# A change to a kernel

A Trainium2 kernel in raw Bass. Each change is traced through the code before it is run; then its result is given, and at the end why.

## The inputs

From the reference program:

~~~python
kernel_name = 'mk_prb_d1_jaxref_r8_616b84'
~~~

The reference program's inputs, by name, type and shape:

~~~text
L0_attn_x: float32 [4, 512, 128]
L0_attn_w_qkv: float32 [384, 128]
L0_attn_w_proj: float32 [128, 128]
L0_attn_b_proj: float32 [128]
L0_attn_rel_bias_table: float32 [32, 16]
L0_ffn_q_nw: float32 [255, 128]
L0_ffn_q_nb: float32 [255]
L0_ffn_q_w1: float32 [256, 128, 16]
L0_ffn_q_b1: float32 [256, 16]
L0_ffn_q_w2: float32 [256, 16, 128]
L0_ffn_q_b2: float32 [256, 128]
L0_ffn_k_nw: float32 [255, 128]
L0_ffn_k_nb: float32 [255]
L0_ffn_k_w1: float32 [256, 128, 16]
L0_ffn_k_b1: float32 [256, 16]
L0_ffn_k_w2: float32 [256, 16, 128]
L0_ffn_k_b2: float32 [256, 128]
L0_ffn_v_nw: float32 [255, 128]
L0_ffn_v_nb: float32 [255]
L0_ffn_v_w1: float32 [256, 128, 16]
L0_ffn_v_b1: float32 [256, 16]
L0_ffn_v_w2: float32 [256, 16, 128]
L0_ffn_v_b2: float32 [256, 128]
L0_ffn_f_nw: float32 [255, 128]
L0_ffn_f_nb: float32 [255]
L0_ffn_f_w1: float32 [256, 128, 16]
L0_ffn_f_b1: float32 [256, 16]
L0_ffn_f_w2: float32 [256, 16, 128]
L0_ffn_f_b2: float32 [256, 128]
~~~

## The kernel

This version passes the check below. Parts that the changes do not touch are left out, as marked.

~~~python
from contextlib import ExitStack
import concourse.bass as bass
from concourse import mybir
F32 = mybir.dt.float32
F32R = mybir.dt.float32r
BF16 = mybir.dt.bfloat16
I32 = mybir.dt.int32
ALU = mybir.AluOpType
ACT = mybir.ActivationFunctionType
X = mybir.AxisListType.X
P = 128
NB, NS = 4, 512
KT = NS // P
NT = NB * KT
H, D = 16, 8
HG = 4
HR = P // HG
NG = H // HG
BUCKETS = 32
SAT = 92
WIN = P + 2 * SAT
STRIP = 2 * NS - P
LEAVES, LW, NODES = 256, 16, 256
LB = P // LW
BLK = LEAVES // LB
TILES = NT + BLK
GT = 4
LOGIT_BANKS = ((2, 3), (4, 5))
PATH_BANKS = (6, 7)
CELL = LEAVES // 8 + 1
CHUNKS = 4
GROUPS = TILES // GT
NTREE = 3
TF = 3
ROW = P + 1
WROW = 2 * P + 1
U = HG * KT
LAG = 4
SLOTS = U + LAG
EARLY = 2
WEIGH_AT = 6
EPS_LN, EPS_SD = 1e-5, 1e-5
LOWEST = -3.0e38
C_ID, C_LQ, C_LK, C_HEAD, C_ONE, C_LEAF, C_B8, C_T, C_REV, C_N = 0, 128, 129, 130, 134, 138, 139, 171, 172, 300
CREDIT = {"ks": 1, "km": 1, "max": 2, "acc": 1, "osb": 1, "pv": 8, "p2": 17, "ot": 1, "pr": 1, "at": 1, "ex": 2,
          "yl": 1, "hr": 1, "hh": 1, "hm": 1, "mk": 1, "yy": 1, "st": 16}
STEPS = NB * NG
STAGE_AT = {"x": 0, "h": 2, "m": 3, "y": 5}
EVERY = 4
TREES_FROM, QK_FROM, ATT_FROM, ROUTE_FROM, F_FROM = -16, 131, 139, 174, 226
ATT_PE, ATT_DVE, ATT_ACT = {"s": 0, "p": 2, "o": 3}, {"s": 0, "o": 3}, {"s": 1, "p": 2}
def slot_of(n, at):
    return n * SLOTS + at
def stages(slot_):
    found = []
    for what, d in STAGE_AT.items():
        for first, start, count in ((0, TREES_FROM, NTREE * GROUPS), (NTREE * GROUPS, F_FROM, GROUPS)):
            k, rest = divmod(slot_ - start - d, EVERY)
            if rest == 0 and 0 <= k < count:
                found.append((what, first + k))
    return found
def qk_at(slot_):
    t = slot_ - QK_FROM
    return [t] if 0 <= t < 2 * NB else []
def attend(delays, slot_):
    return [(k, i) for i in range(NT) for k, d in reversed(delays.items()) if ATT_FROM + 2 * i + d == slot_]
def window(kt):
    return max(0, P * kt - SAT), min(NS, P * kt + P + SAT)
def backward(a):
    (step, n), (one, cols) = a.ap
    return bass.AP(tensor=a.tensor, offset=a.offset + one * (cols - 1), ap=[[step, n], [-one, cols]])
def build(nc, x, wq, wk, wv, wp, bp, table, onehot, cf, cb, nw, nb, wl, b2, out):
    bias_hi = nc.dram_tensor("bias_hi", [H, 2 * NS], F32).ap()
    bias_lo = nc.dram_tensor("bias_lo", [H, 2 * NS], F32).ap()
    bias_bf = nc.dram_tensor("bias_bf", [H, 2 * NS], BF16).ap()
    xs = [nc.dram_tensor(f"xs{t}", [TILES * P, ROW], F32).ap() for t in range(2)]
    ys = [nc.dram_tensor(f"ys{t}", [TILES * P, P], F32).ap() for t in range(NTREE)]
    ctx = ExitStack()
    with ctx:
        def sb(name, shape, dt=F32):
            return ctx.enter_context(nc.sbuf_tensor(name, shape, dt))
        xnT = sb("xnT", [P, NB * NS])
# ... lines 83 to 85 left out
        qs = sb("qs", [P, 2, NS], F32R)
        km = sb("km", [P, 2, HG, NS], F32R)
        ks = sb("ks", [P, NS])
        pt = sb("pt", [P, 2, HG, NS])
        osb = sb("osb", [P, NS])
        v_all = sb("v_all", [P, NT, P])
# ... lines 92 to 99 left out
        wq_s = sb("wq_s", [P, NG, P])
        wk_s = sb("wk_s", [P, NG, P])
# ... lines 102 to 109 left out
        lkc = sb("lkc", [P, 1])
        fc = sb("fc", [P, 2, H])
        fb = sb("fb", [P, 3, H], BF16)
        kl = sb("kl", [P, NG, P], BF16)
        kr = sb("kr", [P, NS], BF16)
        hmask = sb("hmask", [P, HG])
# ... lines 116 to 131 left out
        sm = sb("sm", [P, 5, BLK])
        flat = lambda a: a.rearrange("p a b -> p (a b)")
        t1, t2, t3 = flat(pt[:, 0]), flat(pt[:, 1]), flat(yt[:, 0])
        xn2T = flat(yt[:, 1])
        nodes = flat(v_all[:])
        path_bf = b_pT[:].bitcast(BF16)
        paths = path_bf[:, 0:2 * LEAVES].rearrange("p (h l) -> p h l", h=2)
        blks = path_bf[:, 2 * LEAVES:2 * LEAVES + 2 * (BLK + 2)].rearrange("p (h l) -> p h l", h=2)
        bitsT = flat(yt[:, 2]).bitcast(BF16).rearrange("p (h t) -> p h t", h=2)
        leafT = flat(yt[:, 0]).bitcast(BF16).rearrange("p (h t) -> p h t", h=2)
        nw_f, nb_f = flat(xTs[:])[:, 0:NODES], flat(xTs[:])[:, NODES:2 * NODES]
        yT, bits_f, work_f = flat(yt[:, 0]), flat(yt[:, 1]), flat(yt[:, 2])
        tok = lambda a: a.rearrange("p (t c) -> p t c", c=P)
        f_hi = km[0:H, 0, 0:2].rearrange("p a b -> p (a b)")
        f_lo = km[0:H, 0, 2:4].rearrange("p a b -> p (a b)")
        f_bf = attT[0:H, :].bitcast(BF16)
        bpb = att[:, 0, :]
        tab_s = osb[0:BUCKETS, 0:H]
        nb_rows = osb[0:2 * (NTREE + 1), P:2 * P]
        qT = [flat(t[:]) for t in (xTs, hr, hm, yl)]
        kT = wt[:].rearrange("p a b c -> p (a b c)")
        b_ex = [xl[:].rearrange("p a b c -> p (a b c)")[:, i * NS:(i + 1) * NS] for i in range(2)]
        ps = ctx.enter_context(nc.psum_tensor("ps", [P, 8, NS], F32))
        OB, WB = 4, 6
        BB = {"x": 5, "h": 5, "m": 7, "y": 7}
        FB = (BB["x"], BB["m"])
        VB = (2, 3, 4, 5)
        XB = (4, 5, 0, 1)
        PJ = (1, 0)
        bank = lambda i: ps[:, i, :]
        S = {n: ctx.enter_context(nc.semaphore(n)) for n in (
            "d_ew0 d_ew1 d_ew2 d_ew3 d_x d_c d_w d_u d_b d_f d_z d_n d_sc tc pa oh hb pop nbt d_nb z_mx pl tab_in d_far aug lkc mxc "
            "sl tick rt_in rt_out ones ln_m ln_r ln_sub ln_sq ln_out xT_ps xT_sb xnT_sb tab_ps tab_sb v_ps v_sb lg bit oh5 rk rt id wsc "
            "proj p1 mt p2 pv ot at pr h ex osb ats vr qs ks km max qs2 rc norm acc "
            "lx0 lx1 lw0 lw1 st xT xTs hh hr mk hm yy yl d_nf yT_ps yT_sb "
            "g_y g_v0 g_v1 g_v2 g_v3 g_b g_o0 g_o1 g_o2 g_o3 t_ps t_sb s_ps s_mx s_ex pT_ps pT_sb o_ps y_sb y_add dv d_out").split()}
        LX, LW_ = (S["lx0"], S["lx1"]), (S["lw0"], S["lw1"])
        block = ctx.enter_context(nc.Block())
        @block.sync
        def _(sp):
            for n, k in CREDIT.items():
                sp.sem_inc(S[n], k)
# ... lines 174 to 176 left out
            for i, t in enumerate((xTs, hr)):
                sp.dma_start(flat(t[0:BUCKETS]), onehot[:, i * NS:(i + 1) * NS]).then_inc(S["d_f"], 16)
            sp.dma_start(tab_s, table).then_inc(S["d_f"], 16)
            sp.dma_start(nb_rows, bass.AP(tensor=nb.tensor, offset=0, ap=[[P, 2 * (NTREE + 1)], [1, P]])).then_inc(S["d_nb"], 16)
            for i, bucket in enumerate((BUCKETS // 2 - 1, BUCKETS - 1)):
                sp.dma_start(far[:, i, :], bass.AP(tensor=table.tensor, offset=bucket * H, ap=[[0, P], [1, H]])
                             ).then_inc(S["d_far"], 16)
            sp.dma_start(bpb, bass.AP(tensor=bp.tensor, offset=0, ap=[[0, P], [1, P]])).then_inc(S["d_w"], 16)
            for dst, src in ((wv_s, wv), (wp_s, wp), (wq_s, wq), (wk_s, wk)):
                sp.dma_start(dst[:], src).then_inc(S["d_w"], 16)
            sp.dma_start(nodes[:, 0:NTREE * NODES].rearrange("p (a n) -> p a n", n=NODES), nw[:, 0:NTREE, :]).then_inc(S["d_n"], 16)
            sp.wait_ge(S["z_mx"], 1)
            n = 3
            zeros = flat(mx[:])[:, 0:n * ROW].unsqueeze(1).to_broadcast([P, TILES // n, n * ROW])
            for t in range(2):
                sp.dma_start(xs[t].rearrange("(p a r) c -> p a (r c)", p=P, r=n),
                             zeros).then_inc(S["d_z"], 16)
            sp.wait_ge(S["tab_sb"], 3)
            sp.dma_start(bias_hi, f_hi.bitcast(F32)).then_inc(S["d_b"], 16)
            sp.dma_start(bias_lo, f_lo.bitcast(F32)).then_inc(S["d_b"], 16)
            sp.dma_start(bias_bf, f_bf).then_inc(S["d_b"], 16)
            sp.wait_ge(S["d_b"], 48)
            for dst, tab in ((u_hi, bias_hi), (u_lo, bias_lo)):
                sp.dma_start(dst[:].bitcast(F32), bass.AP(tensor=tab.tensor, offset=NS - P - SAT,
# ... lines 201 to 203 left out
            def rows(n):
                t, m = divmod(n, GROUPS)
                sp.dma_start(xl[:, n % 2], xs[t % 2][m * GT * P:(m + 1) * GT * P, :].rearrange("(t p) c -> p t c", p=P)
                             ).then_inc(LX[n % 2], 16)
            def blocks(n):
                return [sp.value_load(ew[0:1, n * GT + k:n * GT + k + 1], min_val=0, max_val=4 * BLK - 1) for k in range(GT)]
            def weights(block_of, par):
                for k, e in enumerate(block_of):
                    sp.dma_start(wt[:, par, k, :], wl[bass.ds(e, 1), :, :].rearrange("a p c -> p (a c)")).then_inc(LW_[par], 16)
# ... lines 213 to 255 left out
        def _(pool):
            pool.memset(flat(mx[:]), 0.0).then_inc(S["z_mx"], 1)
            pool.memset(xr[:, :, P:ROW], 0.0).then_inc(S["ones"], 1)
            pool.memset(v_aug[:].rearrange("p a b c d -> p (a b c d)"), 1.0).then_inc(S["ones"], 1)
            done = [0]
            def settle(ins):
                done[0] += 1
                ins.then_inc(S["pl"], 1)
                pool.wait_ge(S["pl"], done[0])
            G = nc.gpsimd
            def far_rows():
# ... lines 267 to 282 left out
                settle(G.tensor_tensor(lkc[:], lkc[:], rowm[:, 29:30], ALU.subtract))
                G.tensor_tensor(lkc[:], lkc[:], rowm[:, 30:31], ALU.subtract).then_inc(S["lkc"], 1)
                settle(G.memset(hmask[:], 0.0))
                for j in range(HG):
# ... lines 287 to 295 left out
                pool.sem_inc(S["aug"], 1)
# ... lines 297 to 325 left out
            def left_rows():
                settle(G.memset(left[:].rearrange("p a b -> p (a b)"), -1.0))
                settle(G.affine_select(left[:], left[:], [[-P, KT], [P, KT - 1]], ALU.is_ge, 0.0,
                                       base=P - SAT - 1, channel_multiplier=-1))
                pool.wait_ge(S["d_z"], 32)
                for k in range(2 * HG):
                    c = HR * (k // 2) + 25 + 3 * (k % 2)
                    G.tensor_copy(mx[:, :, c:c + 3], left[:]).then_inc(S["mxc"], 1)
            def scatter(t):
                pool.wait_ge(S["sl"], t + 1)
                if t >= 2:
                    pool.wait_ge(S["mk"], GROUPS * (t - 1) + CREDIT["mk"])
                settle(G.tensor_copy(xr[:, :, P], part_of[:, t, :]))
                for k in range(NT):
                    pool.indirect_dma_start(out=xs[t % 2][:, :], out_offset=bass.IndirectOffsetOnAxis(ap=slot[:, t, k:k + 1], axis=0),
                                            in_=xr[:, k, :], in_offset=None).then_inc(S["d_sc"], 16)
                pool.wait_ge(S["d_sc"], 16 * NT * (t + 1))
            def fetch(dst, src, idx, op, done):
                pool.indirect_dma_start(out=dst, out_offset=None, in_=src[:, :],
                                        in_offset=bass.IndirectOffsetOnAxis(ap=idx, axis=0), compute_op=op).then_inc(done, 16)
            def gather_b2(t):
                for k in range(NT):
                    fetch(yt[:, t, k, :], b2, leaf[:, t, k:k + 1], ALU.bypass, S["g_b"])
            def gather(t):
                pool.wait_ge(S["g_b"], 16 * NT * (t + 1))
                pool.wait_ge(S["st"], 16 * GROUPS * (t + 1) + CREDIT["st"])
                for k in range(NT):
                    fetch(yt[:, t, k, :], ys[t], slot[:, t, k:k + 1], ALU.add, S["g_y"] if t < 2 else S[f"g_v{k // KT}"])
                if t < 2:
                    pool.wait_ge(S["g_y"], 16 * NT * (t + 1))
# ... lines 356 to 360 left out
            far_rows()
            pool.wait_ge(S["d_w"], 16 * 5)
            pool.wait_ge(S["ln_sub"], 1)
            pool.wait_ge(S["ln_sq"], 1)
            nc.gpsimd.tensor_tensor(acc[:], acc[:], bpb.unsqueeze(1).to_broadcast([P, NT, P]), ALU.add).then_inc(S["wsc"], 1)
            left_rows()
            scatter(0)
# ... lines 368 to 389 left out
        def _(dve):
            V = nc.vector
            count = [0]
            def then(ins):
                count[0] += 1
                ins.then_inc(S["dv"], 1)
                dve.wait_ge(S["dv"], count[0])
            col = lambda c, n=1: cst[:, c:c + n]
            lg_bank = lambda k: bank(k).rearrange("p (t n) -> p t n", n=NODES)
            HT = NT // 2
            rev = ps[0:H, WB:WB + 2, :]
            two = lambda a: a.rearrange("p (a b) -> p a b", a=2)
            def table_high():
                dve.wait_ge(S["tab_ps"], 1)
                V.tensor_copy(two(f_hi), rev).then_inc(S["tab_sb"], 1)
            def table_low():
                dve.wait_ge(S["tab_sb"], 1)
                V.tensor_tensor(two(f_lo), rev, two(f_hi).bitcast(F32), ALU.subtract).then_inc(S["tab_sb"], 1)
                V.tensor_copy(two(f_bf), rev).then_inc(S["tab_sb"], 1)
            def inverse_root(k, nth):
                v, r, e = st[:, k, :], st[:, 6, :], st[:, 7, :]
                dve.wait_ge(S["rt_in"], nth)
                dve.wait_ge(S["rt_out"], nth)
                then(V.reciprocal(r, st[:, 5, :]))
                then(V.tensor_tensor(e, r, r, ALU.mult))
                then(V.tensor_tensor(e, e, v, ALU.mult))
                then(V.tensor_scalar(e, e, -0.5, 1.5, ALU.mult, ALU.add))
                then(V.tensor_tensor(v, r, e, ALU.mult))
# ... lines 418 to 458 left out
            for k in range(4):
                dve.wait_ge(S["xT_ps"], k + 1)
                V.tensor_copy(xnT[:, k * NS:(k + 1) * NS], bank(k)).then_inc(S["xnT_sb"], 1)
            table_low()
            dve.wait_ge(S["d_w"], 16 * 5)
            dve.wait_ge(S["d_c"], 32)
            V.tensor_copy(rev_r[:], col(C_REV, P)).then_inc(S["wsc"], 1)
            V.tensor_scalar(wq_s[:], wq_s[:], float(D) ** -0.5, None, ALU.mult).then_inc(S["wsc"], 1)
            dve.wait_ge(S["ones"], 2)
            def decide(t, nbv, bits, work, where):
# ... lines 469 to 509 left out
            def ranked(t, work, rank):
                here = work.bitcast(BF16)[:, 30 * NT:62 * NT].rearrange("p (t n) -> p t n", n=BLK)
                dve.wait_ge(S["rk"], t + 1)
                c = lambda i, n=BLK: sm[:, i, 0:n]
                then(V.tensor_scalar(whole[:], ps[:, rank[1], 0:BLK], float(P - 1), None, ALU.add))
                then(V.tensor_scalar(whole[:], whole[:], -P, None, ALU.bitwise_and))
                then(V.tensor_copy(c(0), whole[:]))
                yield
                V.memset(c(2), 1.0)
                then(V.memset(c(3), 0.0))
                then(V.tensor_tensor_scan(c(3), c(2), c(0), 0.0, ALU.mult, ALU.add))
                then(V.tensor_tensor(c(1), c(3), c(0), ALU.subtract))
                rows = work[:, 32 * NT:64 * NT].rearrange("p (t n) -> p t n", n=BLK)
                V.tensor_tensor(rows, bank(rank[0]).rearrange("p (t n) -> p t n", n=BLK),
                                c(1).unsqueeze(1).to_broadcast([P, NT, BLK]), ALU.add).then_inc(S["rt"], 1)
                dve.wait_ge(S["rt"], t + 1)
                yield
                then(V.tensor_tensor(rows, rows, here, ALU.mult))
                then(V.tensor_reduce(st[:, 5, :], rows, X, ALU.add))
                V.tensor_copy(slot[:, t, :], st[:, 5, :]).then_inc(S["sl"], 1)
                then(V.tensor_scalar(c(2), c(3), col(C_T), None, ALU.is_le))
                then(V.tensor_reduce(sm[:, 4, 0:1], c(2), X, ALU.add))
                then(V.tensor_scalar(ewc[:, t:t + 1], sm[:, 4, 0:1], float(BLK - 1), float(BLK * t), ALU.min, ALU.add))
                dve.sem_inc(S["id"], 1)
            def bits_of(i):
                t, c = divmod(i, CHUNKS)
                for h in range(2):
                    dve.wait_ge(S["lg"], 2 * i + h + 1)
                    V.tensor_scalar(bitsT[:, h, c * NS:(c + 1) * NS], bank(LOGIT_BANKS[i % 2][h]), nbT[:, t, h:h + 1], None,
                                    ALU.is_gt).then_inc(S["bit"], 1)
            def places(t, work):
                cells = ps[:, 0:2, 0:NT // 2 * CELL].rearrange("p a (t n) -> p a t n", n=CELL)
                dve.wait_ge(S["hb"], t + 1)
                V.tensor_copy(work.bitcast(BF16)[:, 30 * NT:62 * NT].rearrange("p (a t n) -> p a t n", a=2, n=BLK),
                              cells[:, :, :, 0:BLK])
                then(V.tensor_scalar(leaf[:, t, :].rearrange("p (a t) -> p a t", a=2), cells[:, :, :, BLK], float(LEAVES * t), None,
                                     ALU.add))
                dve.sem_inc(S["oh5"], 1)
                then(V.tensor_scalar(part_of[:, t, :], leaf[:, t, :], LB - 1, None, ALU.bitwise_and))
            for i in range(NTREE * CHUNKS + 3):
                if i < NTREE * CHUNKS:
                    bits_of(i)
                if i == 0:
                    dve.wait_ge(S["pop"], 1)
                    V.tensor_scalar(pop[:], ps[:, PATH_BANKS[0], 0:2], -0.5, -3.0, ALU.mult, ALU.add).then_inc(S["pop"], 1)
                t, c = divmod(i, CHUNKS)
                if c == 1 and t > 0:
                    places(t - 1, t1)
                if c == 2 and t > 0:
                    for _ in ranked(t - 1, t1, (0, 1)):
                        pass
            def split_q(n, par):
                dve.wait_ge(S["h"], 2 * n + 2)
                V.scalar_tensor_tensor(qs[:, par], qs[:, par].bitcast(F32), col(C_LQ), bank(PJ[0]), ALU.mult, ALU.add
                                       ).then_inc(S["qs"], 1)
            def split_k(n, par):
                dve.wait_ge(S["h"], 2 * n + 1)
                dve.wait_ge(S["km"], HG * n + 1)
                V.scalar_tensor_tensor(ks[:], ks[:], lkc[:, 0:1], bank(PJ[1]), ALU.mult, ALU.add).then_inc(S["ks"], 1)
                dve.wait_ge(S["ks"], n + 1 + CREDIT["ks"])
                for j in range(HG):
                    V.tensor_scalar(km[:, par, j], ks[:], hmask[:, j:j + 1], None, ALU.mult).then_inc(S["km"], 1)
            def row_max(n, g, u):
                qt, j = divmod(u, HG)
                dve.wait_ge(S["p1"], U * n + u + 1)
                dve.sem_inc(S["tick"], 1)
                b0 = P * qt
                V.tensor_tensor_reduce(out=bank(u % 2), in0=bank(u % 2), in1=strip[:, HG * g + j, b0:b0 + NS],
                                       scale=1.0, scalar=LOWEST, op0=ALU.add, op1=ALU.max,
                                       accum_out=mx[:, qt, HR * j + 24:HR * j + 25]).then_inc(S["max"], 1)
            def sub_max(n, par):
                dve.wait_ge(S["mt"], n + 1)
                V.tensor_tensor(qs[:, par], qs[:, par].bitcast(F32), bank(WB), ALU.subtract).then_inc(S["qs2"], 1)
            def normalise(n, b, g):
                dve.wait_ge(S["ot"], n + 1 + CREDIT["ot"])
                if g == 0:
                    dve.wait_ge(S["at"], b + CREDIT["at"])
                o = bank(WB).rearrange("p (t j r) -> p t j r", t=KT, r=HR)
                V.reciprocal(rc[:], o[:, :, :, D]).then_inc(S["rc"], 1)
                dve.wait_ge(S["rc"], n + 1)
                a = att[:, :, g * HG * D:(g + 1) * HG * D].rearrange("p t (j d) -> p t j d", d=D)
                V.tensor_tensor(a, o[:, :, :, 0:D], rc[:].unsqueeze(3).to_broadcast([P, KT, HG, D]), ALU.mult
                                ).then_inc(S["norm"], 1)
            def add_out(b):
                dve.wait_ge(S["pr"], b + 1 + CREDIT["pr"])
                if b == NB - 1:
                    dve.wait_ge(S["y_add"], NB)
                a = acc[:, b * KT:(b + 1) * KT, :]
                V.tensor_tensor(a, a, bank(WB).rearrange("p (t c) -> p t c", c=P), ALU.add).then_inc(S["acc"], 1)
            def stage(k, n):
                if k == "m":
                    dve.wait_ge(S["mk"], n + 1 + CREDIT["mk"])
                    dve.wait_ge(S["hr"], n + 1 + CREDIT["hr"])
                    dve.wait_ge(S["yy"], n + CREDIT["yy"])
                    V.scalar_tensor_tensor(flat(hm[:]), bank(BB[k]), col(C_LEAF), flat(hr[:]), ALU.is_equal, ALU.mult
                                           ).then_inc(S["hm"], 1)
                elif k == "y":
                    dve.wait_ge(S["yy"], n + 1 + CREDIT["yy"])
                    dve.wait_ge(S["st"], 16 * n + CREDIT["st"])
                    V.tensor_copy(flat(yl[:]), bank(BB[k])).then_inc(S["yl"], 1)
            def route_y():
                for k in range(4):
                    dve.wait_ge(S["yT_ps"], k + 1)
                    V.tensor_copy(yT[:, k * NS:(k + 1) * NS], bank(FB[k % 2])).then_inc(S["yT_sb"], 1)
                    if k % 2:
                        yield
                dve.wait_ge(S["d_nf"], 32)
                then(V.tensor_scalar(nb_f, nb_f, -1.0, None, ALU.mult))
                yield
                yield from decide(TF, nb_f, bits_f.bitcast(BF16)[:, 0:NT * NODES].rearrange("p (t n) -> p t n", n=NODES), work_f,
                                  [(k, FB[k % 2]) for k in range(8)])
                yield from ranked(TF, work_f, FB)
            def attention(k, i):
                if k == "s":
                    dve.wait_ge(S["s_ps"], i + 1)
                    V.tensor_reduce(st[:, 6, i:i + 1], bank(BB["x"]), X, ALU.max, negate=True).then_inc(S["s_mx"], 1)
                else:
                    dve.wait_ge(S["o_ps"], i + 1)
                    then(V.reciprocal(st[:, 7, i:i + 1], st[:, 5, i:i + 1]))
                    V.scalar_tensor_tensor(xr[:, i, 0:P], ps[:, BB["m"], 0:P], st[:, 7, i:i + 1], xr[:, i, 0:P],
                                           ALU.mult, ALU.add).then_inc(S["y_sb"], 1)
            route_f = route_y()
            def step(n):
# ... lines 633 to 637 left out
                if nxt and g > 0:
                    split_k(n + 1, 1 - par)
                    split_q(n + 1, 1 - par)
                for at in range(SLOTS):
                    if at == 2 and g > 0:
# ... lines 643 to 648 left out
                        attention(k, i)
                    if slot_of(n, at) >= ROUTE_FROM:
                        next(route_f, None)
                if g == NG - 1:
                    if nxt:
                        sub_max(n + 1, 1 - par)
                    normalise(n, b, g)
                    if n + 2 < STEPS:
                        split_k(n + 2, par)
                        split_q(n + 2, par)
                    add_out(b)
            dve.wait_ge(S["d_u"], 48)
            dve.wait_ge(S["lkc"], 1)
            split_k(0, 0)
            split_q(0, 0)
            dve.wait_ge(S["d_z"], 32)
            for at in range(SLOTS):
                if at >= LAG:
                    row_max(0, 0, at - LAG)
                for k, i in stages(slot_of(-1, at)):
                    stage(k, i)
            sub_max(0, 0)
            split_k(1, 1)
            split_q(1, 1)
            for n in range(STEPS):
                step(n)
        @block.scalar
        def _(act):
            A = nc.scalar
            def root(nth, k):
                act.wait_ge(S["rt_in"], nth)
                A.activation(st[:, 5, :], st[:, k, :], ACT.Sqrt).then_inc(S["rt_out"], 1)
# ... lines 681 to 688 left out
            for i in range(NT // 2, NT):
                last = A.activation(tok(t1)[:, i], tok(t1)[:, i], ACT.Copy, scale=st[:, 4, i:i + 1], accum_out=st[:, 2, i:i + 1])
            last.then_inc(S["ln_out"], 1)
            root(2, 3)
# ... lines 693 to 698 left out
            for k in range(4):
                act.wait_ge(S["xT_ps"], 4 + k + 1)
                A.activation(xn2T[:, k * NS:(k + 1) * NS], bank(XB[k]), ACT.Copy).then_inc(S["xT_sb"], 1)
            def tile_blocks(t):
                act.wait_ge(S["id"], t + 1)
                act.dma_start(ew[0:1, t * TILES:(t + 1) * TILES], ewc[0:TILES, t:t + 1]).then_inc(S[f"d_ew{t}"], 16)
            act.wait_ge(S["pop"], 2)
            for i in range(NTREE * CHUNKS):
                t, c = divmod(i, CHUNKS)
                if c == 1 and t == 2:
                    tile_blocks(0)
                for h in range(2):
                    act.wait_ge(S["pa"], 2 * i + h + 1)
                    A.activation(leafT[:, h, c * NS:(c + 1) * NS], bank(PATH_BANKS[h]), ACT.Relu, bias=pop[:, h:h + 1]
                                 ).then_inc(S["oh"], 1)
            for k in range(4):
                act.wait_ge(S["v_ps"], k + 1)
                A.activation(flat(v_all[:, 4 * k:4 * k + 4, :]), bank(VB[k]), ACT.Copy).then_inc(S["v_sb"], 1)
            tile_blocks(1)
            tile_blocks(2)
            def high(n, which, par):
                act.wait_ge(S["proj"], 2 * n + 2 - which)
                if which == 0:
                    act.wait_ge(S["p2"], U * n + 1)
                    A.activation(qs[:, par], bank(PJ[0]), ACT.Copy).then_inc(S["h"], 1)
                else:
                    act.wait_ge(S["km"], HG * n + 1)
                    A.activation(ks[:].bitcast(F32R), bank(PJ[1]), ACT.Copy).then_inc(S["h"], 1)
            def values(n, b, g, par):
                act.wait_ge(S["pv"], KT * n + 4)
                A.activation(v_aug[:, par, :, :, 0:D],
                             v_all[:, b * KT:(b + 1) * KT, g * HG * D:(g + 1) * HG * D].rearrange("p t (j d) -> p t j d", d=D),
                             ACT.Copy).then_inc(S["vr"], 1)
            def exps(n, g, u):
                kt, j = divmod(u, HG)
                act.wait_ge(S["p2"], U * n + u + 1 + CREDIT["p2"])
                act.wait_ge(S["pv"], KT * n + kt - 1 + CREDIT["pv"])
                A.activation(pt[:, kt % 2, j, :], bank(2 + u % 2), ACT.Exp).then_inc(S["ex"], 1)
            def stage(k, n, par):
                if k == "x":
                    act.wait_ge(S["xT"], n + 1)
                    act.wait_ge(S["hh"], n + CREDIT["hh"])
                    A.activation(flat(xTs[:]), bank(BB[k]), ACT.Copy).then_inc(S["xTs"], 1)
                elif k == "h":
                    act.wait_ge(S["hh"], n + 1 + CREDIT["hh"])
                    act.wait_ge(S["hm"], n + CREDIT["hm"])
                    for i in range(GT):
                        last = A.activation(hr[:, i, :], ps[:, BB[k], i * P:(i + 1) * P],
                                            ACT.Relu if n < NTREE * GROUPS else ACT.Gelu, bias=wt[:, par, i, 2 * P:WROW])
                    last.then_inc(S["hr"], 1)
            def qk_out(t):
                act.wait_ge(S["t_ps"], t + 1)
                if t == 2 * NB - 2:
                    act.wait_ge(S["st"], 16 * NTREE * GROUPS + CREDIT["st"])
                b_ = t // 2
                A.activation(kT[:, b_ * NS:(b_ + 1) * NS] if t % 2 else qT[b_], bank(BB["xm"[t % 2]]), ACT.Copy,
                             scale=1.0 if t % 2 else float(P) ** -0.5).then_inc(S["t_sb"], 1)
            def attention(k, i):
                if k == "s":
                    act.wait_ge(S["s_mx"], i + 1)
                    if i >= 2:
                        act.wait_ge(S["pT_ps"], i - 1)
                    A.activation(b_ex[i % 2], bank(BB["x"]), ACT.Exp, bias=st[:, 6, i:i + 1], accum_out=st[:, 5, i:i + 1]
                                 ).then_inc(S["s_ex"], 1)
                else:
                    act.wait_ge(S["pT_ps"], i + 1)
                    if i >= 1:
                        act.wait_ge(S["o_ps"], i)
                    A.activation(b_pT[:], bank(BB["m"]), ACT.Copy).then_inc(S["pT_sb"], 1)
            def step(n):
                b, g = divmod(n, NG)
# ... lines 770 to 786 left out
                act.wait_ge(S["ot"], n + CREDIT["ot"])
                A.activation(osb[:], bank(OB), ACT.Copy).then_inc(S["osb"], 1)
                if g == NG - 1:
                    if n + 2 < STEPS:
                        high(n + 2, 1, 1)
                        high(n + 2, 0, 1)
                    if nxt:
                        for u in range(EARLY - 1):
                            exps(n + 1, 0, u)
                    act.wait_ge(S["at"], b + 1 + CREDIT["at"])
                    act.wait_ge(S["pr"], b + CREDIT["pr"])
                    A.activation(attT[:], bank(WB), ACT.Copy).then_inc(S["ats"], 1)
            act.wait_ge(S["ones"], 2)
            act.wait_ge(S["d_b"], 48)
            high(0, 1, 0)
            high(0, 0, 0)
            values(0, 0, 0, 0)
            act.wait_ge(S["wsc"], 3)
            for at in range(SLOTS):
                for k, i in stages(slot_of(-1, at)):
                    stage(k, i, i % 2)
            high(1, 1, 1)
            high(1, 0, 1)
            for u in range(EARLY - 1):
                exps(0, 0, u)
            for n in range(STEPS):
                step(n)
        @block.tensor
        def _(pe):
            T = nc.tensor
            ident = cst[:, C_ID:C_ID + P]
            quarter = lambda b_, k: ps[:, b_, k * P:(k + 1) * P]
            pe.wait_ge(S["tab_in"], 1)
            for i, t in enumerate((xTs, hr)):
                b_ = WB + i
                last = T.matmul(ps[0:H, b_, :], tab_s, flat(t[0:BUCKETS]), start=True, stop=True)
            last.then_inc(S["tab_ps"], 1)
            pe.wait_ge(S["d_c"], 32)
# ... lines 825 to 827 left out
            def transposes(src, banks, halves):
                for k, b_ in enumerate(banks):
                    if k % 2 == 0:
                        pe.wait_ge(S["ln_out"], halves)
                    if halves == 4 and k >= 2:
                        pe.wait_ge(S["xnT_sb"], k - 1)
                    for i in range(4):
                        last = T.transpose(quarter(b_, i), src(4 * k + i), ident)
                    last.then_inc(S["xT_ps"], 1)
# ... lines 837 to 840 left out
            def logits(i):
                t, c = divmod(i, CHUNKS)
                if i >= 2:
                    pe.wait_ge(S["bit"], 2 * i - 2)
                for h in range(2):
                    T.matmul(bank(LOGIT_BANKS[i % 2][h]), nws[t][:, h * P:(h + 1) * P], xn2T[:, c * NS:(c + 1) * NS],
                             start=True, stop=True).then_inc(S["lg"], 1)
            def follow(i):
                c = i % CHUNKS
                pe.wait_ge(S["bit"], 2 * i + 2)
                if i == 0:
                    pe.wait_ge(S["pop"], 2)
                else:
                    pe.wait_ge(S["oh"], 2 * i)
                for h in range(2):
                    for k in range(2):
                        last = T.matmul(bank(PATH_BANKS[h]), paths[:, k, h * P:(h + 1) * P], bitsT[:, k, c * NS:(c + 1) * NS],
                                        start=k == 0, stop=k == 1)
                    last.then_inc(S["pa"], 1)
            def settled(i):
                t, c = divmod(i, CHUNKS)
                pe.wait_ge(S["oh"], 2 * i + 2)
                if c == 0 and t > 0:
                    pe.wait_ge(S["rt"], t)
                for k in range(4 * c, 4 * c + 4):
                    half, n = divmod(k, NT // 2)
                    for h in range(2):
                        last = T.matmul(ps[:, half, n * CELL:(n + 1) * CELL], leafT[:, h, k * P:(k + 1) * P], blks[:, h, 0:CELL],
                                        start=h == 0, stop=h == 1)
                if c == CHUNKS - 1:
                    last.then_inc(S["hb"], 1)
            def ranks(t, work, rank):
                wb = work.bitcast(BF16)
                o = wb[:, 30 * NT:62 * NT].rearrange("p (t n) -> p t n", n=BLK)
                tri, ones = cbt[:, 0], cbt[:, 1]
                pe.wait_ge(S["oh5"], t + 1)
                T.matmul(bank(rank[0]), tri, wb[:, 30 * NT:62 * NT], start=True, stop=False)
                for i in range(NT - 1):
                    T.matmul(ps[:, rank[0], (i + 1) * BLK:], ones, o[:, i:i + 1, :].to_broadcast([P, NT - 1 - i, BLK]),
                             start=False, stop=i == NT - 2)
                for i in range(NT):
                    last = T.matmul(ps[:, rank[1], 0:BLK], ones, o[:, i, :], start=i == 0, stop=i == NT - 1)
                last.then_inc(S["rk"], 1)
            pe.wait_ge(S["xnT_sb"], 4)
            pe.wait_ge(S["xT_sb"], 4)
            pe.wait_ge(S["d_n"], 16)
            def ancestors():
                pe.wait_ge(S["tc"], 1)
                pe.wait_ge(S["tab_sb"], 3)
                for h in range(2):
                    for k in range(2):
                        last = T.matmul(ps[:, PATH_BANKS[0], h:h + 1], paths[:, k, h * P:(h + 1) * P], cbt[:, 1, 0:1],
                                        start=k == 0, stop=k == 1)
                last.then_inc(S["pop"], 1)
            for i in range(NTREE * CHUNKS + 3):
                if i < NTREE * CHUNKS:
                    logits(i)
                if i == 0:
                    ancestors()
                t, c = divmod(i, CHUNKS)
                if c == 2 and t > 0:
                    ranks(t - 1, t1, (0, 1))
                if 1 <= i <= NTREE * CHUNKS:
                    follow(i - 1)
                if 2 <= i <= NTREE * CHUNKS + 1:
                    settled(i - 2)
            pe.wait_ge(S["d_w"], 16 * 5)
            for k in range(4):
                for i in range(4):
                    last = T.matmul(quarter(VB[k], i), xnT[:, (4 * k + i) * P:(4 * k + i + 1) * P], wv_s[:], start=True, stop=True)
                last.then_inc(S["v_ps"], 1)
            pe.wait_ge(S["v_sb"], 4)
            def project(n, b, g, which):
                last = T.matmul(bank(PJ[which]), (wq_s, wk_s)[which][:, g, :], xnT[:, b * NS:(b + 1) * NS],
                                start=True, stop=which == 0)
                if which:
                    last = T.matmul(bank(PJ[1]), kl[:, g, :], kr[:], start=False, stop=True)
                last.then_inc(S["proj"], 1)
            def scores_q(n, u, par):
                qt, j = divmod(u, HG)
                if u == 0:
                    pe.wait_ge(S["qs"], n + 1)
                if u < HG:
                    pe.wait_ge(S["km"], HG * n + j + 1 + CREDIT["km"])
                pe.wait_ge(S["max"], U * n + u - 1 + CREDIT["max"])
                T.matmul(bank(u % 2), qs[:, par, qt * P:(qt + 1) * P], backward(km[:, par, j, :]), start=True, stop=True
                         ).then_inc(S["p1"], 1)
            def scores_k(n, g, u, par):
                kt, j = divmod(u, HG)
                if u == 0:
                    pe.wait_ge(S["qs2"], n + 1)
                pe.wait_ge(S["ex"], U * n + u - 1 + CREDIT["ex"])
                lo, hi = window(kt)
                u0 = lo - P * kt + SAT
                T.matmul(bank(2 + u % 2), km[:, par, j, kt * P:(kt + 1) * P], qs[:, par, :], start=True, stop=False)
                for half, stop in ((u_hi, False), (u_lo, True)):
                    last = T.matmul(ps[:, 2 + u % 2, lo:hi], rev_r[:], half[:, HG * g + j, u0:u0 + hi - lo], start=False, stop=stop)
                last.then_inc(S["p2"], 1)
            def weigh(n, kt, par):
                pe.wait_ge(S["ex"], U * n + HG * kt + HG + CREDIT["ex"])
                if kt == 0:
                    pe.wait_ge(S["vr"], n + 1)
                    pe.wait_ge(S["osb"], n + CREDIT["osb"])
                for j in range(HG):
                    last = T.matmul(ps[HR * j:HR * j + HR, OB, :], v_aug[:, par, kt, j, :], pt[:, kt % 2, j, :],
                                    start=kt == 0, stop=kt == KT - 1)
                last.then_inc(S["pv"], 1)
# ... lines 948 to 960 left out
            def tokens_first(n):
                pe.wait_ge(S["osb"], n + 1 + CREDIT["osb"])
                if n + 1 < STEPS:
                    pe.wait_ge(S["qs2"], n + 2)
                else:
                    pe.wait_ge(S["norm"], n)
                for k in range(KT):
                    last = T.transpose(quarter(WB, k), osb[:, k * P:(k + 1) * P], ident)
                last.then_inc(S["ot"], 1)
            def output(b, following):
                pe.wait_ge(S["norm"], b * NG + NG)
                for k in range(KT):
                    last = T.transpose(quarter(WB, k), att[:, k, :], ident)
                last.then_inc(S["at"], 1)
                if following is not None:
                    scores_k(following, 0, EARLY - 1, 0)
                pe.wait_ge(S["ats"], b + 1)
                for k in range(KT):
                    last = T.matmul(quarter(WB, k), attT[:, k * P:(k + 1) * P], wp_s[:], start=True, stop=True)
                last.then_inc(S["pr"], 1)
# ... lines 981 to 1004 left out
            def qk_in(t):
                if t == 0:
                    pe.wait_ge(S["hr"], NTREE * GROUPS + CREDIT["hr"])
                    pe.wait_ge(S["g_y"], 16 * NT * 2)
                elif t == 1:
                    pe.wait_ge(S["yl"], NTREE * GROUPS + CREDIT["yl"])
                else:
                    pe.wait_ge(S["t_sb"], t - 1)
                for i in range(KT):
                    last = T.transpose(quarter(BB["xm"[t % 2]], i), yt[:, t % 2, t // 2 * KT + i, :], ident)
                last.then_inc(S["t_ps"], 1)
            def y_transposed(k):
                if k < 2:
                    pe.wait_ge(S["y_sb"], NT)
                else:
                    pe.wait_ge(S["yT_sb"], k - 1)
                for i in range(4):
                    last = T.transpose(quarter(FB[k % 2], i), xr[:, 4 * k + i, 0:P], ident)
                last.then_inc(S["yT_ps"], 1)
            def y_logits(k):
                if k < 2:
                    pe.wait_ge(S["yT_sb"], 4)
                    pe.wait_ge(S["d_nf"], 32)
                else:
                    pe.wait_ge(S["bit"], 8 * TF + k - 1)
                for i in range(2):
                    last = T.matmul(ps[:, FB[k % 2], i * NODES:(i + 1) * NODES], yT[:, (2 * k + i) * P:(2 * k + i + 1) * P],
                                    nw_f, start=True, stop=True)
                last.then_inc(S["lg"], 1)
# ... lines 1034 to 1057 left out
            def route_y(after):
                for k in {0: (0, 1), 1: (2, 3)}.get(after, ()):
                    y_transposed(k)
                for k in {3: (0, 1), 4: (2,), 5: (3,), 6: (4,), 7: (5,), 8: (6,), 9: (7,)}.get(after, ()):
                    y_logits(k)
                if after == 14:
                    ranks(TF, work_f, FB)
            def step(n):
# ... lines 1066 to 1072 left out
                for at in range(SLOTS):
                    if (EARLY if g == 0 else 0) <= at < U:
                        scores_k(n, g, at, par)
                    if at == 0 and nxt and g > 0:
                        project(n + 1, (n + 1) // NG, (n + 1) % NG, 0)
                    if at == 2 and g > 0:
                        tokens_first(n - 1)
# ... lines 1080 to 1089 left out
                    route_y(slot_of(n, at) - ROUTE_FROM)
                if g == NG - 1:
                    if nxt:
                        max_rows(n + 1)
                    if n + 2 < STEPS:
                        project(n + 2, b + 1, 1, 1)
                        project(n + 2, b + 1, 1, 0)
                    tokens_first(n)
                    if nxt:
                        for u in range(EARLY - 1):
                            scores_k(n + 1, 0, u, 0)
                    output(b, n + 1 if nxt else None)
            pe.wait_ge(S["wsc"], 3)
            pe.wait_ge(S["aug"], 1)
            pe.wait_ge(S["rt"], NTREE)
            project(0, 0, 0, 1)
            project(0, 0, 0, 0)
            for at in range(SLOTS):
                if at >= LAG:
                    scores_q(0, at - LAG, 0)
                for k, i in stages(slot_of(-1, at)):
                    stage(k, i, i % 2)
            max_rows(0)
            project(1, 0, 1, 1)
            project(1, 0, 1, 0)
            pe.wait_ge(S["d_u"], 48)
            for u in range(EARLY):
                scores_k(0, 0, u, 0)
            for n in range(STEPS):
                step(n)
def bucket_of(distance):
    import numpy as np
    edges = np.array([1, 2, 3, 4, 5, 6, 7, 8, 12, 16, 23, 32, 46, 64, 91])
    return (distance > 0) * (BUCKETS // 2) + np.searchsorted(edges, np.abs(distance), side="right")
def constants():
# ... lines 1125 to 1127 left out
    c[:, C_ID:C_ID + P] = np.eye(P)
    c[:, C_LQ] = -((p % HR >= 2 * D) & (p % HR < 3 * D)).astype(np.float32)
    c[:, C_LK] = -((p % HR >= D) & (p % HR < 2 * D)).astype(np.float32)
    for j in range(HG):
# ... lines 1132 to 1141 left out
def kernel(**inp):
# ... lines 1143 to 1149 left out
    def spread(w_part, parts):
        o = np.zeros((P, NG, HG, HR), np.float32)
        v = w_part.T.reshape(P, NG, HG, D)
        for k in range(parts):
            o[:, :, :, k * D:(k + 1) * D] = v
        return o.reshape(P, NG, P)
# ... lines 1156 to 1175 left out
    args = [nc.dram_tensor(f"in_{k}", v.shape, mybir.dt.from_np(v.dtype), kind="ExternalInput").ap() for k, v in arrays.items()]
    out = nc.dram_tensor("out", (NB, NS, P), F32, kind="ExternalOutput").ap()
# ... lines 1178 to 1181 left out
~~~

## The check

Each version is built for the chip and then run in the instruction-level simulator with its race detector on. The run must end, and the outputs must be finite and agree with the reference within bounds. A version can fail by a data race, a semaphore race, a deadlock, NaN or inf, wrong values, a read of memory that it has not written, or a refusal by the build. The simulator fills memory that was never written with NaN and refuses most reads of bytes that still belong to an earlier tile. The race detector takes semaphore waits and drains, with what follows from them, as order. Queue order serves between TensorE's matmuls and transposes, except in the row-tile case below; on another engine it does not order a compute instruction's write after an earlier compute instruction's read, whatever the distance. It also counts as data races, when nothing orders them, two engines on one PSUM bank and 32-partition quadrant, reads included; two matmuls from different row tiles of one tiling mode into one bank and quadrant; and two Pool instructions in which different Q7 cores both read or both write the same 16 partitions, the cores being counted from each operand's start partition. A wait on an engine's compute instruction covers its earlier compute instructions. Most reads of SBUF or PSUM bytes last written under another tensor's name are refused, padding included.

## Change 1, to the kernel above

~~~diff
--- before.py
+++ after.py
@@ -158,6 +158,7 @@
         VB = (2, 3, 4, 5)
         XB = (4, 5, 0, 1)
         PJ = (1, 0)
+        pj = lambda n, which: PATH_BANKS[which] if n == 0 else PJ[which]
         bank = lambda i: ps[:, i, :]
         S = {n: ctx.enter_context(nc.semaphore(n)) for n in (
             "d_ew0 d_ew1 d_ew2 d_ew3 d_x d_c d_w d_u d_b d_f d_z d_n d_sc tc pa oh hb pop nbt d_nb z_mx pl tab_in d_far aug lkc mxc "
@@ -537,6 +538,17 @@
                     dve.wait_ge(S["lg"], 2 * i + h + 1)
                     V.tensor_scalar(bitsT[:, h, c * NS:(c + 1) * NS], bank(LOGIT_BANKS[i % 2][h]), nbT[:, t, h:h + 1], None,
                                     ALU.is_gt).then_inc(S["bit"], 1)
+            def split_q(n, par):
+                dve.wait_ge(S["h"], 2 * n + 2)
+                V.scalar_tensor_tensor(qs[:, par], qs[:, par].bitcast(F32), col(C_LQ), bank(pj(n, 0)), ALU.mult, ALU.add
+                                       ).then_inc(S["qs"], 1)
+            def split_k(n, par):
+                dve.wait_ge(S["h"], 2 * n + 1)
+                dve.wait_ge(S["km"], HG * n + 1)
+                V.scalar_tensor_tensor(ks[:], ks[:], lkc[:, 0:1], bank(pj(n, 1)), ALU.mult, ALU.add).then_inc(S["ks"], 1)
+                dve.wait_ge(S["ks"], n + 1 + CREDIT["ks"])
+                for j in range(HG):
+                    V.tensor_scalar(km[:, par, j], ks[:], hmask[:, j:j + 1], None, ALU.mult).then_inc(S["km"], 1)
             def places(t, work):
                 cells = ps[:, 0:2, 0:NT // 2 * CELL].rearrange("p a (t n) -> p a t n", n=CELL)
                 dve.wait_ge(S["hb"], t + 1)
@@ -555,20 +567,14 @@
                 t, c = divmod(i, CHUNKS)
                 if c == 1 and t > 0:
                     places(t - 1, t1)
+                    if t == NTREE:
+                        dve.wait_ge(S["d_b"], 48)
+                        dve.wait_ge(S["lkc"], 1)
+                        split_k(0, 0)
+                        split_q(0, 0)
                 if c == 2 and t > 0:
                     for _ in ranked(t - 1, t1, (0, 1)):
                         pass
-            def split_q(n, par):
-                dve.wait_ge(S["h"], 2 * n + 2)
-                V.scalar_tensor_tensor(qs[:, par], qs[:, par].bitcast(F32), col(C_LQ), bank(PJ[0]), ALU.mult, ALU.add
-                                       ).then_inc(S["qs"], 1)
-            def split_k(n, par):
-                dve.wait_ge(S["h"], 2 * n + 1)
-                dve.wait_ge(S["km"], HG * n + 1)
-                V.scalar_tensor_tensor(ks[:], ks[:], lkc[:, 0:1], bank(PJ[1]), ALU.mult, ALU.add).then_inc(S["ks"], 1)
-                dve.wait_ge(S["ks"], n + 1 + CREDIT["ks"])
-                for j in range(HG):
-                    V.tensor_scalar(km[:, par, j], ks[:], hmask[:, j:j + 1], None, ALU.mult).then_inc(S["km"], 1)
             def row_max(n, g, u):
                 qt, j = divmod(u, HG)
                 dve.wait_ge(S["p1"], U * n + u + 1)
@@ -658,9 +664,6 @@
                         split_q(n + 2, par)
                     add_out(b)
             dve.wait_ge(S["d_u"], 48)
-            dve.wait_ge(S["lkc"], 1)
-            split_k(0, 0)
-            split_q(0, 0)
             dve.wait_ge(S["d_z"], 32)
             for at in range(SLOTS):
                 if at >= LAG:
@@ -711,19 +714,14 @@
                     act.wait_ge(S["pa"], 2 * i + h + 1)
                     A.activation(leafT[:, h, c * NS:(c + 1) * NS], bank(PATH_BANKS[h]), ACT.Relu, bias=pop[:, h:h + 1]
                                  ).then_inc(S["oh"], 1)
-            for k in range(4):
-                act.wait_ge(S["v_ps"], k + 1)
-                A.activation(flat(v_all[:, 4 * k:4 * k + 4, :]), bank(VB[k]), ACT.Copy).then_inc(S["v_sb"], 1)
-            tile_blocks(1)
-            tile_blocks(2)
             def high(n, which, par):
                 act.wait_ge(S["proj"], 2 * n + 2 - which)
                 if which == 0:
                     act.wait_ge(S["p2"], U * n + 1)
-                    A.activation(qs[:, par], bank(PJ[0]), ACT.Copy).then_inc(S["h"], 1)
+                    A.activation(qs[:, par], bank(pj(n, 0)), ACT.Copy).then_inc(S["h"], 1)
                 else:
                     act.wait_ge(S["km"], HG * n + 1)
-                    A.activation(ks[:].bitcast(F32R), bank(PJ[1]), ACT.Copy).then_inc(S["h"], 1)
+                    A.activation(ks[:].bitcast(F32R), bank(pj(n, 1)), ACT.Copy).then_inc(S["h"], 1)
             def values(n, b, g, par):
                 act.wait_ge(S["pv"], KT * n + 4)
                 A.activation(v_aug[:, par, :, :, 0:D],
@@ -800,6 +798,11 @@
             act.wait_ge(S["d_b"], 48)
             high(0, 1, 0)
             high(0, 0, 0)
+            for k in range(4):
+                act.wait_ge(S["v_ps"], k + 1)
+                A.activation(flat(v_all[:, 4 * k:4 * k + 4, :]), bank(VB[k]), ACT.Copy).then_inc(S["v_sb"], 1)
+            tile_blocks(1)
+            tile_blocks(2)
             values(0, 0, 0, 0)
             act.wait_ge(S["wsc"], 3)
             for at in range(SLOTS):
@@ -884,6 +887,12 @@
             pe.wait_ge(S["xnT_sb"], 4)
             pe.wait_ge(S["xT_sb"], 4)
             pe.wait_ge(S["d_n"], 16)
+            def project(n, b, g, which):
+                last = T.matmul(bank(pj(n, which)), (wq_s, wk_s)[which][:, g, :], xnT[:, b * NS:(b + 1) * NS],
+                                start=True, stop=which == 0)
+                if which:
+                    last = T.matmul(bank(pj(n, 1)), kl[:, g, :], kr[:], start=False, stop=True)
+                last.then_inc(S["proj"], 1)
             def ancestors():
                 pe.wait_ge(S["tc"], 1)
                 pe.wait_ge(S["tab_sb"], 3)
@@ -904,18 +913,18 @@
                     follow(i - 1)
                 if 2 <= i <= NTREE * CHUNKS + 1:
                     settled(i - 2)
+                if i == NTREE * CHUNKS + 1:
+                    pe.wait_ge(S["d_w"], 16 * 5)
+                    pe.wait_ge(S["wsc"], 3)
+                    pe.wait_ge(S["aug"], 1)
+                    project(0, 0, 0, 1)
+                    project(0, 0, 0, 0)
             pe.wait_ge(S["d_w"], 16 * 5)
             for k in range(4):
                 for i in range(4):
                     last = T.matmul(quarter(VB[k], i), xnT[:, (4 * k + i) * P:(4 * k + i + 1) * P], wv_s[:], start=True, stop=True)
                 last.then_inc(S["v_ps"], 1)
             pe.wait_ge(S["v_sb"], 4)
-            def project(n, b, g, which):
-                last = T.matmul(bank(PJ[which]), (wq_s, wk_s)[which][:, g, :], xnT[:, b * NS:(b + 1) * NS],
-                                start=True, stop=which == 0)
-                if which:
-                    last = T.matmul(bank(PJ[1]), kl[:, g, :], kr[:], start=False, stop=True)
-                last.then_inc(S["proj"], 1)
             def scores_q(n, u, par):
                 qt, j = divmod(u, HG)
                 if u == 0:
@@ -1099,11 +1108,7 @@
                         for u in range(EARLY - 1):
                             scores_k(n + 1, 0, u, 0)
                     output(b, n + 1 if nxt else None)
-            pe.wait_ge(S["wsc"], 3)
-            pe.wait_ge(S["aug"], 1)
             pe.wait_ge(S["rt"], NTREE)
-            project(0, 0, 0, 1)
-            project(0, 0, 0, 0)
             for at in range(SLOTS):
                 if at >= LAG:
                     scores_q(0, at - LAG, 0)
~~~

### Trace

1. The hunks, in order.
- `pj` is new: banks 6, 7 for n = 0, and `PJ` (1, 0) otherwise.
- DVE: `split_q` and `split_k` are defined earlier and read `bank(pj(...))`. They touch `ks`, `qs`, `km`, `hmask`, `lkc`.
- DVE tree loop: at t == 3, c == 1 (i = 13), after `places(2)`, come waits `d_b` 48 and `lkc` 1, then both splits.
- DVE prologue: the `lkc` wait and both splits are gone.
- ACT: the `v_sb` copies and `tile_blocks(1)`, `(2)` leave the end of the tree loop. `high` reads `pj` banks.
- ACT: those copies and tile blocks return after `high(0, 0, 0)` and just before `values(0, 0, 0, 0)`.
- PE: `project` moves up and uses `pj`. At i = 13, after `settled(11)`, come waits `d_w` 80, `wsc` 3, `aug` 1 and both projections of n = 0. All but the `d_w` wait leave the prologue, where `rt` 3 remains.

2. Are banks 6 and 7 free at i = 13? Their last tree writer is `follow(11)` at i = 12, read by ACT's Relu activations 22 and 23. `settled(11)` runs `pe.wait_ge(S["oh"], 2 * i + 2)`, which is 24, so all 24 reads are done before `project(0, 0, 0, 1)` writes bank 7. The early `pop` read of bank 6 by DVE is covered by PE's `pop` 2 wait. The banks are free.

3. Could two engines meet in these banks? PE writes bank 7 (`proj` 1), then bank 6 (`proj` 2). ACT reads 7 after `proj` 1 and 6 after `proj` 2. DVE reads 7 after `h` 1 while ACT may be on 6, and reads 6 after `h` 2. No bank is shared at one time. The next writers are prologue stages. `stages(slot_of(-1, at))` gives x at slot -16 (at = 4), h at -14, m at -13 (at = 7, bank 7). At at = 4, `scores_q(0, 0, 0)` comes first with `qs` 1. `split_q` follows `split_k` on DVE, so that wait covers both reads. Bank 6 as `WB` is written later still.

4. Banks 0 and 1: `ranks(2)` writes them at i = 14, after `oh5` 3. `pe.wait_ge(S["rt"], NTREE)` remains ahead of `scores_q(0, 0)` and covers DVE's `ranked(2)` reads. `project(1, ...)` has n = 1 and keeps banks 1 and 0 after `max_rows(0)`, whose position is unchanged. Its body is left out.

5. Can the new order lock up? PE at i = 13 needs `oh` 24, `wsc` 3 (two from DVE before the loop, one from Pool before `scatter(0)`) and `aug` 1. Printed Pool code reaches these without a late DVE event; parts of `far_rows` are left out. DVE issues `places(2)` before the splits, so PE's `ranks(2)` gets `oh5` 3 regardless. ACT's `high(0, 1, 0)` needs `proj` 1 and `km` 1, the latter a credit. `high(0, 0, 0)` needs `p2` 1, against a credit of 17. DVE gets `h` 1 and 2 and goes on to `ranked(2)`, which gives `id` 3 for `tile_blocks(2)`. PE's `v_sb` 4 wait is met by ACT after `high`. No cycle is visible.

6. Do `km` writes hit the bias table? `f_hi` and `f_lo` lie in `km[0:H, 0]` and SP stores them. The added `d_b` 48 wait on DVE covers three stores of 16 each, and ACT also waits for 48. Closed.

7. Is `hmask` ready? Pool signals `lkc` before it fills `hmask`, so `lkc` 1 is not enough alone. `split_k` also waits for `h` 1, which follows `proj` 1, which follows PE's `aug` 1 after the mask's writes. The chain survives the move. `kl`, `kr` and scaled `wq_s` rest on `aug` and `wsc`.

8. The moved ACT block has a new neighbour. Its last copies write `v_all` in four parts, `flat(v_all[:, 4 * k:4 * k + 4, :])`. `values(0, 0, 0, 0)` then reads `v_all[:, 0:4, 0:32]`, which the k = 0 copy wrote on the same engine. Does a wait stand between them?
- Before the change: PE ran `pe.wait_ge(S["v_sb"], 4)`, then `project(0, ...)`. ACT's `high(0, 1, 0)` waited for `proj` 1, so ACT learned that all four copies had completed before `values`.
- After the change: `proj` 1 and 2 come before `v_ps` 1, and both `high` calls come before the copies. That chain no longer passes through `v_sb`.

9. The remaining waits between copy 0 and `values(0)` are tested.
- `v_ps` 2, 3 and 4 come from PE matmuls that wait for no `v_sb`.
- `id` 2 and 3 come from DVE's `ranked`, whose ACT dependence reaches only `h` 2, before the copies.
- The two `ew` DMAs are issued from ACT's queue and nothing waits for them there.
- `pv` 4 is met by the credit of 8.
- `wsc` 3 stands after `values`.
None implies `v_sb` 1.

10. Does queue order close it? The Trainium skill, on its VectorE page, states that same-engine read-after-write is not made safe by the drain, and names a ScalarE accumulator output read as a stale `scale` as another case. It also says one intervening DVE op removed the staleness seen there, so on silicon three later copies may hide this one. The check, however, takes waits and drains, with what follows from them, as order, and between compute instructions it gives queue order only to TensorE's matmuls and transposes, except in the row-tile case. The kernel follows that rule: `rc`, `ks` and `tab_sb` are each waited on by the engine that increments them. The read stays unordered.

11. Other moved reads: the `v_all` copies overwrite `nodes`, read by logits that PE finished before `v_ps`. Banks 2 to 5 are free through `bit` 24, waited for in `follow(11)`. Both hold.

12. Ranking: the bank move, the `km` alias and the mask are ordered. The one fault found is the `v_all` write by ACT's k = 0 copy against the read in `values(0, 0, 0, 0)`, whose only ordering went through `v_sb`, PE and `proj`. It is absent on every schedule, so a data-race report is expected. The remaining doubt is whether the detector credits ACT's queue order for a read after a write.

Verdict before the run: it fails with a data race (chance of passing: 22 in 100).

### Result

The version failed with a data race.

~~~text
RaceCondition: Single-core race (core 0)
READ(v_all) without proper synchronization with prior op WRITE(v_all) which is Activation instruction #67, but this READ is only synchronized with Activation instructions through #66.
Prior Instruction I-5762 : ACT Activation wait:S[v_ps]>=1 out=[dt.float32@v_all_set:[[2048, 128], [1, 512]]] in=[dt.float32@ps_set+1024:[[4096, 128], [1, 512]], 0, 1, 0] func=ActivationFunctionType.Copy  update:S[v_sb]++1
Current Instruction I-5774 : ACT Activation wait:S[pv]>=4 out=[dt.float32@v_aug_set:[[1024, 128], [32, 16], [1, 8]]] in=[dt.float32@v_all_set:[[2048, 128], [128, 4], [1, 32]], 0, 1, 0] func=ActivationFunctionType.Copy  update:S[vr]++1
~~~

## Trying a fix

Steps 8 to 10 found this fault. Prior I-5762 is ACT's k = 0 copy into `v_all` (Activation #67, `v_ps` 1); current I-5774 is `values(0, 0, 0, 0)`, behind `pv` 4 and synchronized only through #66. ACT must wait for the copies' `v_sb` before that read.

~~~diff
--- before.py
+++ after.py
@@ -804,4 +804,5 @@
             tile_blocks(1)
             tile_blocks(2)
+            act.wait_ge(S["v_sb"], 4)
             values(0, 0, 0, 0)
             act.wait_ge(S["wsc"], 3)
~~~

`v_sb` carries no credit and its four printed increments are ACT's own copies, all ahead of the new wait. Count 4 therefore proves all of them complete and also serves later `values` calls. The copies need only `v_ps`, which PE gives without waiting for `values`, so no new cycle appears. The remaining risk is a second race from the early projections or splits that the first report hid, likely small after steps 2 to 7. Chance of passing: 87 in 100.

The patched version passed the check.

The run confirms that the wait on `v_sb` removes the race and that no other fault lay behind it in the simulator; the patched version was not run on a chip. The patch cures the fault and keeps every move of the change. A count of 1 would serve the reported read, which lies within the first copy, so count 4 also waits for three copies that this read does not need. The wait could also stand before `tile_blocks(1)`.

## Why change 1 failed

The case turns on a rule of the check: waits and drains, with what follows from them, give order, and between compute instructions queue order serves only TensorE's matmuls and transposes, except in the row-tile case. Before the change, PE's wait for all four copies stood ahead of its first projection, and ACT's `high` waited for that projection. This round trip through PE ordered the read, though no wait on ACT named the copies.

For a chip the case is unclear. The VectorE page measured same-engine stale reads, one with a ScalarE accumulator output, but also says one intervening DVE op removed the staleness. Here three more copies stand between writer and reader on ScalarE, and the simulator's report does not tell whether a chip would read stale data.

The trace in hindsight. Steps 8 to 10 decided it, and they hold: step 8 found the lost chain, step 9 ruled out the other waits, and step 10 applied the check's rule. The result settles the doubt left in step 12, whether queue order would be credited: it was not. Step 4 rested on `max_rows`, whose body is left out, and step 5 on `far_rows` and step 7 on the mask's fill, both partly left out; the patched version keeps those moves and passes, which supports them.

To carry over. On an engine other than TensorE, a later read of the engine's own writes may be ordered only by a round trip through another engine. When the writes, the read, or a wait or signal of that trip is moved, check that the trip still starts after the writes and ends before the read.
